# A change to a kernel

A Trainium2 kernel in raw Bass. Each change is traced through the code before it is run; then its result is given, and at the end why.

## The inputs

From the reference program:

~~~python
kernel_name = 'mk_audio_tower_d1_tok_audfeat1024_r4_fa134e'
~~~

The reference program's inputs, by name, type and shape:

~~~text
x: float32 [4, 512, 256]
L0_tok_general_token: float32 [1, 1, 256]
L0_tok_W_qkv: float32 [256, 768]
L0_tok_b_qkv: float32 [768]
L0_tok_W_proj: float32 [256, 256]
L0_tok_b_proj: float32 [256]
L0_tok_ln_g: float32 [256]
L0_tok_ln_b: float32 [256]
L0_attn_pos: float32 [511, 1, 256]
L0_attn_in_proj_weight: float32 [768, 256]
L0_attn_in_proj_bias: float32 [768]
L0_attn_pos_proj_weight: float32 [256, 256]
L0_attn_pos_proj_bias: float32 [256]
L0_attn_out_proj_weight: float32 [256, 256]
L0_attn_out_proj_bias: float32 [256]
L0_attn_r_w_bias: float32 [16, 16]
L0_attn_r_r_bias: float32 [16, 16]
L0_ffn_gate_w: float32 [32, 256]
L0_ffn_gate_bias: float32 [32]
L0_ffn_expert_gate: float32 [32, 128, 256]
L0_ffn_expert_up: float32 [32, 128, 256]
L0_ffn_expert_down: float32 [32, 256, 128]
L0_ffn_shared_gate: float32 [256, 256]
L0_ffn_shared_up: float32 [256, 256]
L0_ffn_shared_down: float32 [256, 256]
~~~

## The kernel

This version passes the check below. Parts that the changes do not touch are left out, as marked.

~~~python
from contextlib import ExitStack
import numpy as np
import concourse.bass as bass
from concourse import mybir
F32 = mybir.dt.float32
F32R = mybir.dt.float32r
ALU = mybir.AluOpType
ACT = mybir.ActivationFunctionType
AX_X = mybir.AxisListType.X
B, N, C, H = 4, 512, 256, 16
HD = C // H
L = N + 1
LP = 516
HALF = LP // 2
KC = C // 128
SCALE = float(HD) ** -0.5
EPS = 1e-5
NCH = 5
CH = 103
QSIZE = [CH] * 4 + [LP - 4 * CH]
KSIZE = [CH] * 4 + [L - 4 * CH]
PAIRS = H // 2
GROUPS = H // 4
TILES = B * NCH
T = B * L
REL = 2 * B - 1
QKVB = 3 * C + REL * H
# ... lines 28 to 34 left out
def f32(ap):
    return ap.bitcast(F32)
# ... lines 37 to 42 left out
            m = nc.tensor.matmul(out, a, b, start=first and i == 0, stop=last and i == n - 1)
            i += 1
    return m
def token_attention(nc, d, h0):
    with ExitStack() as ctx:
        def sb(name, shape, dt=F32):
            return ctx.enter_context(nc.sbuf_tensor("a_" + name, shape, dt))
        def sem(name):
            return ctx.enter_context(nc.semaphore("a_" + name))
        x = sb("x", [128, KC, B, LP])
# ... lines 53 to 63 stand in the diff
        wlo = sb("wlo", [128, KC, 2, PAIRS * 128], F32R)
        vhi = sb("vhi", [128, KC, C], F32R)
# ... lines 66 to 72 stand in the diff
        negm = sb("negm", [128, 4, NCH])
        mcols = sb("mcols", [128, 2, NCH, 128])
# ... lines 75 to 82 stand in the diff
        loaded = sem("loaded")
        gt_pe = sem("gt_pe")
        gt_dve = sem("gt_dve")
        gt_act = sem("gt_act")
        w_high = sem("w_high")
        w_low = sem("w_low")
        x_high = sem("x_high")
        x_low = sem("x_low")
        filled = [sem(f"filled{i}") for i in range(3)]
        freed = [sem(f"freed{i}") for i in range(3)]
# ... lines 93 to 104 stand in the diff
        for s in range(1, 5):
            if s == 1:
                order += [("V", s, i) for i in range(NCH)]
            order += [("X", s, 0), ("X", s, 1), ("P", s, 2), ("P", s, 3)]
            for i in range(20):
# ... lines 110 to 116 stand in the diff
        START = len(PRO)
        BODY = len(order) // 3
        at_body = {t: START + i for i, t in enumerate(order)}
        at_tail = {t: START + i for i, t in enumerate(tail)}
        class Use:
            def __init__(self, u, b=0):
                self.slot = u % 3
                self.tile = ring[self.slot]
                self.n = u // 3 + b * BODY
        def use(t, b, last):
            return Use((at_tail if last else at_body)[t], b)
        def consumed(eng, u):
            eng.wait_ge(freed[u.slot], u.n + 1)
        def fill_wait(pe, u, first=False):
            if not first:
                pe.wait_ge(freed[u.slot], u.n)
        with nc.Block() as block:
# ... lines 134 to 145 stand in the diff
            def _(pe):
                gp = ps_o[:, 0, :]
                pe.wait_ge(loaded, LOADED)
                for j in range(KC):
                    for k in range(KC):
                        m = nc.tensor.matmul(gp[:, j:j + 1], w_proj[:, k, 128 * j:128 * j + 128],
                                             cols[:, GT + k:GT + k + 1], start=k == 0, stop=k == KC - 1)
                m.then_inc(gt_pe, 1)
                pe.wait_ge(gt_dve, 1)
                for k in range(KC):
                    m = nc.tensor.matmul(gp[:, 2:3], mean_all[:], g[:, k:k + 1], start=k == 0, stop=k == KC - 1)
                m.then_inc(gt_pe, 1)
                pe.wait_ge(gt_dve, 3)
                for k in range(KC):
                    m = nc.tensor.matmul(gp[:, 3:4], mean_all[:], g[:, 4 + k:5 + k], start=k == 0, stop=k == KC - 1)
                m.then_inc(gt_pe, 1)
                def project(u, pair, qk, first=False):
                    fill_wait(pe, u, first)
                    c0 = pair * 128
                    for half in range(2):
                        hs = slice(half * HALF, half * HALF + HALF)
                        m = split_matmul(nc, u.tile[:, half, 0:HALF],
                                         [(whi[:, k, qk, c0:c0 + 128], wlo[:, k, qk, c0:c0 + 128]) for k in range(KC)],
                                         [(xhi[:, k, hs], xlo[:, k, hs]) for k in range(KC)])
                    m.then_inc(filled[u.slot], 1)
                def values(u, c):
                    fill_wait(pe, u)
                    ks = slice(c * CH, c * CH + KSIZE[c])
                    split_matmul(nc, u.tile[0:KSIZE[c], 0, 0:C],
# ... lines 175 to 189 stand in the diff
                    fill_wait(pe, u)
                    for c in range(NCH):
                        lo, hi = c * CH, c * CH + QSIZE[c]
                        for half in range(2):
                            a, z = max(lo, half * HALF), min(hi, half * HALF + HALF)
                            if a < z:
                                m = nc.tensor.matmul(u.tile[:, half, a - half * HALF:z - half * HALF],
                                                     mcols[0:QSIZE[c], pl, c, :], ident[0:QSIZE[c], a - lo:z - lo],
                                                     start=True, stop=True)
                    m.then_inc(filled[u.slot], 1)
                def key_scores(u, grp, i):
                    fill_wait(pe, u)
                    r, pair = head(grp, i % 4)
# ... lines 203 to 210 stand in the diff
                    for half in range(2):
                        for j in range(4):
                            if half == 0:
                                consumed(pe, use(("T", s, 4 * c + j), b, last))
                            m = nc.tensor.matmul(ps_o[32 * j:32 * j + 32, half, 0:HALF],
                                                 vaug[0:KSIZE[c], c, 4 * grp + j, :],
                                                 probs[0:KSIZE[c], (4 * c + j) % 8, half * HALF:half * HALF + HALF],
                                                 start=c == 0, stop=c == NCH - 1)
                    return m
                pe.wait_ge(w_high, 2)
                pe.wait_ge(w_low, 2)
                pe.wait_ge(x_high, 1)
                pe.wait_ge(x_low, 1)
                for u in range(4):
# ... lines 225 to 230 stand in the diff
                    project(Use(24 + i), 2, i)
                def batch(b, last):
                    for s in range(1, 5):
                        grp = s - 1
                        ahead = not (last and s == 4)
                        if s == 1:
                            for i in range(NCH):
                                values(use(("V", s, i), b, last), i)
                        pe.wait_ge(mcols_ready, b * 4 + s)
                        for i in range(2):
                            turn_max(use(("X", s, i), b, last), i)
                        if ahead:
                            for i in (2, 3):
                                project(use(("P", s, i), b, last), 2 * (s % 4) + 1, i % 2)
                        for i in range(2):
                            consumed(pe, use(("X", s, i), b, last))
                        if s == 1:
                            for i in range(NCH):
                                consumed(pe, use(("V", s, i), b, last))
                        for i in range(20):
                            key_scores(use(("T", s, i), b, last), grp, i)
                            if i % 4 == 3 and i >= 7:
                                if i == 7:
                                    pe.wait_ge(o_copied, b * 4 + s)
                                weigh_values(grp, i // 4 - 1, b, s, last)
                            if ahead:
                                if i == 0:
                                    for k in (2, 3):
                                        consumed(pe, use(("P", s, k), b, last))
                                row_scores(use(("M", s, i), b, last), s % 4, i)
                        weigh_values(grp, NCH - 1, b, s, last).then_inc(o_full, 1)
                        if ahead and not (last and s == 3):
                            if s == 3:
                                pe.wait_ge(x_high, b + 2)
                                pe.wait_ge(x_low, b + 2)
                            for i in range(2):
                                project(use(("P", s, i), b, last), 2 * ((s + 1) % 4), i)
# ... lines 268 to 284 stand in the diff
                batch(B - 1, True)
            @block.scalar
            def _(act):
                act.sem_inc(o_copied, 1)
                act.wait_ge(loaded, LOADED)
                nc.scalar.activation(whi[:], w_qk[:], ACT.Copy).then_inc(w_high, 1)
                nc.scalar.activation(vhi[:], w_v[:], ACT.Copy).then_inc(w_high, 1)
                act.wait_ge(gt_dve, 4)
                nc.scalar.activation(g[:, 8:9], g[:, 7:8], ACT.Sqrt).then_inc(gt_act, 1)
                def split_x(b):
                    nc.scalar.activation(xhi[:], x[:, :, bass.ds(b, 1), :].rearrange("p k b n -> p k (b n)"),
                                         ACT.Copy).then_inc(x_high, 1)
                def high_part(u, pair, qk):
                    act.wait_ge(filled[u.slot], u.n + 1)
                    cb = CB_QK + qk * PAIRS + pair
                    nc.scalar.activation(part[:, u.slot, :].rearrange("p (h n) -> p h n", h=2), u.tile[:, :, 0:HALF],
                                         ACT.Identity, bias=cols[:, cb:cb + 1],
                                         scale=cols[:, MASK + qk:MASK + qk + 1]).then_inc(part_ready, 1)
# ... lines 303 to 308 left out
                def batch(b, last):
                    for s in range(1, 5):
                        if not (last and s == 4):
                            for i in (2, 3):
                                high_part(use(("P", s, i), b, last), 2 * (s % 4) + 1, i % 2)
                        if s == 3 and not last:
                            split_x(b + 1)
                        for i in range(20):
                            u = use(("T", s, i), b, last)
                            act.wait_ge(filled[u.slot], u.n + 1)
                            sz = KSIZE[i // 4]
                            nc.scalar.activation(probs[0:sz, i % 8, :].rearrange("p (h n) -> p h n", h=2),
                                                 u.tile[0:sz, :, 0:HALF], ACT.Exp,
                                                 scale=SCALE).then_inc(freed[u.slot], 1)
                        act.wait_ge(o_full, b * 4 + s)
                        act.wait_ge(ctx_ready, b * 4 + s)
                        nc.scalar.activation(osb[:].rearrange("p (h n) -> p h n", h=2), ps_o[:, :, 0:HALF],
                                             ACT.Copy).then_inc(o_copied, 1)
# ... lines 327 to 332 stand in the diff
            @block.vector
            def _(dve):
                gp = ps_o[:, 0, :]
                def c_(i, n=1):
                    return cols[:, i:i + n]
                dve.sem_inc(ctx_ready, 1)
                dve.wait_ge(gt_pe, 1)
                nc.vector.tensor_tensor(g[:, 0:2], gp[:, 0:2], c_(B_P, 2), ALU.add).then_inc(gt_dve, 1)
                dve.wait_ge(gt_pe, 2)
                dve.wait_ge(gt_dve, 1)
                nc.vector.tensor_scalar(g[:, 2:4], g[:, 0:2], gp[:, 2:3], None, ALU.subtract).then_inc(gt_dve, 1)
                dve.wait_ge(gt_dve, 2)
                nc.vector.tensor_tensor(g[:, 4:6], g[:, 2:4], g[:, 2:4], ALU.mult).then_inc(gt_dve, 1)
                dve.wait_ge(gt_pe, 3)
                nc.vector.tensor_scalar(g[:, 7:8], gp[:, 3:4], EPS, None, ALU.add).then_inc(gt_dve, 1)
                dve.wait_ge(gt_act, 1)
                nc.vector.reciprocal(g[:, 9:10], g[:, 8:9]).then_inc(gt_dve, 1)
                dve.wait_ge(gt_dve, 5)
                nc.vector.scalar_tensor_tensor(g[:, 10:11], g[:, 9:10], g[:, 9:10], g[:, 7:8], ALU.mult,
                                               ALU.mult).then_inc(gt_dve, 1)
                dve.wait_ge(gt_dve, 6)
                nc.vector.tensor_scalar(g[:, 11:12], g[:, 10:11], -0.5, 1.5, ALU.mult, ALU.add).then_inc(gt_dve, 1)
                dve.wait_ge(gt_dve, 7)
                nc.vector.tensor_scalar(g[:, 12:14], g[:, 2:4], g[:, 9:10], g[:, 11:12], ALU.mult,
                                        ALU.mult).then_inc(gt_dve, 1)
                dve.wait_ge(gt_dve, 8)
                nc.vector.tensor_tensor(g[:, 14:16], g[:, 12:14], c_(LN_G, 2), ALU.mult).then_inc(gt_dve, 1)
                dve.wait_ge(gt_dve, 9)
                nc.vector.tensor_tensor(g[:, 16:18], g[:, 14:16], c_(LN_B, 2), ALU.add).then_inc(gt_x, 1)
                dve.wait_ge(gt_x, 1)
                for k in range(KC):
                    m = nc.vector.tensor_scalar(x[:, k, :, N], ident[:, 0:B], 0.0, g[:, 16 + k:17 + k],
                                                ALU.mult, ALU.add)
                m.then_inc(gt_dve, 1)
                dve.wait_ge(w_high, 2)
                nc.vector.tensor_tensor(wlo[:], w_qk[:], f32(whi[:]), ALU.subtract).then_inc(w_low, 1)
                nc.vector.tensor_tensor(vlo[:], w_v[:], f32(vhi[:]), ALU.subtract).then_inc(w_low, 1)
                def split_x(b):
                    dve.wait_ge(x_high, b + 1)
                    nc.vector.tensor_tensor(xlo[:], x[:, :, bass.ds(b, 1), :].rearrange("p k b n -> p k (b n)"),
                                            f32(xhi[:]), ALU.subtract).then_inc(x_low, 1)
# ... lines 374 to 383 stand in the diff
                    nc.vector.tensor_reduce(mx[0:sz, i % 4, i // 4:i // 4 + 1], u.tile[0:sz, :, 0:HALF],
                                            mybir.AxisListType.XY, ALU.max).then_inc(freed[u.slot], 1)
                    if i == 19:
                        consumed(dve, u)
                def negate(n):
                    nc.vector.tensor_scalar(negm[:], mx[:], -1.0, None, ALU.mult).then_inc(neg_done, 1)
                    dve.wait_ge(neg_done, n + 1)
                    nc.vector.tensor_copy(mhi[:], negm[:]).then_inc(high_done, 1)
                    dve.wait_ge(high_done, n + 1)
                    cols_of = mcols[:].rearrange("p l c (e r) -> p l e c r", e=2)
# ... lines 394 to 396 left out
                    nc.vector.tensor_tensor(cols_of[:, :, :, :, 49], neg4, hi4, ALU.subtract).then_inc(mcols_ready, 1)
# ... lines 398 to 408 left out
                def batch(b, last):
                    for s in range(1, 5):
                        ahead = not (last and s == 4)
                        if s == 1:
                            for c in range(NCH):
                                u = use(("V", s, c), b, last)
                                dve.wait_ge(filled[u.slot], u.n + 1)
                                nc.vector.tensor_tensor(
                                    vaug[0:KSIZE[c], c, :, 0:HD],
                                    u.tile[0:KSIZE[c], 0, 0:C].rearrange("p (h d) -> p h d", h=H),
                                    rows[0:KSIZE[c], 0, :].rearrange("p (h d) -> p h d", h=H),
                                    ALU.add).then_inc(freed[u.slot], 1)
# ... lines 421 to 427 stand in the diff
                                operand(use(("P", s, i), b, last), 2 * (s % 4) + 1, i % 2, b * 16 + 4 * s + i)
                        if s == 3 and not last:
                            split_x(b + 1)
                        if ahead:
                            for i in range(20):
                                maxima(use(("M", s, i), b, last), i)
                            negate(b * 4 + s)
                        if ahead and not (last and s == 3):
                            for i in range(2):
# ... lines 437 to 446 stand in the diff
                        nc.vector.tensor_tensor(h0[:, bass.ds(b * NCH + c, 1), :].rearrange("p t f -> p (t f)"),
                                                u.tile[0:CH, 0, 0:C], rows[0:CH, 1, :],
                                                ALU.add).then_inc(freed[u.slot], 1)
                with dve.Fori(0, B - 1) as b:
                    batch(b, False)
                batch(B - 1, True)
def relative_attention(nc, d, h0, route, y, xh, xl):
    with ExitStack() as ctx:
        def sb(name, shape, dt=F32):
            return ctx.enter_context(nc.sbuf_tensor("b_" + name, shape, dt))
        def sem(name):
            return ctx.enter_context(nc.semaphore("b_" + name))
# ... lines 459 to 472 left out
        ident = sb("ident", [128, 128])
# ... lines 474 to 527 left out
        ctx_ready = sem("ctx_ready")
# ... lines 529 to 549 left out
        with nc.Block() as block:
            @block.sync
            def _(sp):
                for dst, name in ((w_pos, "w_pos"), (pos, "pos"), (own, "own"), (small, "small"), (w_q, "w_q"),
                                  (ident, "ident"), (out_row, "out_row"), (gate_row, "gate_row"), (rw_row, "rw_row"),
                                  (w_out, "w_out"), (w_gate, "w_gate")):
                    sp.dma_start(dst[:], d[name]).then_inc(loaded, 16)
                sp.dma_start(w_in[:, :, 0:3 * C], d["w_in"]).then_inc(loaded, 16)
                sp.dma_start(in_rows[:, 0:3 * C], d["in_rows"]).then_inc(loaded, 16)
            LOADED = 13 * 16
            @block.tensor
            def _(pe):
                pe.wait_ge(loaded, LOADED)
# ... lines 563 to 578 left out
                def turn(b, n):
                    pe.wait_ge(xn_ready, n + 1)
                    pe.wait_ge(lo_ready, n - 1 + 2)
                    for k in range(KC):
                        m = nc.tensor.transpose(tp[b % 2][:, k * 128:k * 128 + CH], xn[:, b % 2, 128 * k:128 * k + 128],
                                                ident[0:CH, 0:CH])
# ... lines 585 to 594 left out
                with pe.Fori(0, NCH) as c:
# ... lines 596 to 600 left out
                    pe.wait_ge(ctx_ready, c + 1)
                    for b in range(B):
                        n = c * B + b
                        pe.wait_ge(c_copied, n - 1 + 2)
                        for k in range(KC):
                            m = nc.tensor.transpose(tp[b % 2][:, 256 + k * 128:256 + k * 128 + CH],
                                                    ctx_t[:, b, 128 * k:128 * k + 128], ident[0:CH, 0:CH])
# ... lines 608 to 614 left out
                with pe.Fori(0, NCH) as c:
                    for b in range(B):
# ... lines 617 to 621 left out
                        for k in range(KC):
                            nc.tensor.transpose(tp[b % 2][:, k * 128:k * 128 + CH], xn[:, b % 2, 128 * k:128 * k + 128],
                                                ident[0:CH, 0:CH])
                            m = nc.tensor.transpose(pq[b % 2][:, 0, k * 128:k * 128 + CH],
                                                    hs[:, b % 2, 128 * k:128 * k + 128], ident[0:CH, 0:CH])
# ... lines 627 to 633 left out
                for t in range(TILES):
                    if t % 4 == 0 and t >= 8:
                        pe.wait_ge(w_stored, t // 4 - 1)
                    m = nc.tensor.transpose(pq[t // 4 % 2][0:2 * E, 0, t % 4 * CH:t % 4 * CH + CH], w64[:, t, :],
                                            ident[0:CH, 0:CH])
# ... lines 639 to 641 left out
            def _(pool):
                with pool.Fori(0, NCH) as c:
                    pool.wait_ge(qkv_read, c * B + B + 2)
                    for t in (2, 3):
                        for s in range(B):
                            m = nc.gpsimd.tensor_tensor(prod[:, t, s, :], qkvb[:, t * QKVB:t * QKVB + C],
                                                        qkvb[:, s * QKVB + C:s * QKVB + 2 * C], ALU.mult)
                    m.then_inc(qk_done, 1)
                pool.wait_ge(h_done, TILES)
                with pool.Fori(0, NCH) as c:
                    for b in range(B):
                        n = c * B + b
                        pool.wait_ge(t2, n - 1 + 2)
                        nc.gpsimd.tensor_copy(hs[:, b % 2, :], h0[:, bass.ds(b * NCH + c, 1), :].rearrange(
                            "p t f -> p (t f)")).then_inc(h_copied, 1)
                        pool.wait_ge(x2lo, n + 1 + 2)
                        pos_ = b * NCH + c
# ... lines 659 to 663 left out
            def _(act):
                act.wait_ge(rel_ready, 2)
                nc.scalar.activation(inhi[:], w_in[:], ACT.Copy)
                nc.scalar.activation(ghi[:], w_gate[:], ACT.Copy).then_inc(setup_act, 1)
                act.wait_ge(stats_done, 1)
                nc.scalar.activation(stat[:, TMP, :], stat[:, VAR, :], ACT.Sqrt).then_inc(sq, 1)
                with act.Fori(0, NCH) as c:
                    for b in range(B):
# ... lines 672 to 674 left out
                        nc.scalar.activation(hT[:, b % 2, :, :],
                                             tp[b % 2][:, 0:256].rearrange("p (k n) -> p k n", k=KC)[:, :, 0:CH],
                                             ACT.Copy).then_inc(hi_ready, 1)
                    act.wait_ge(shifted, c + 1)
                    nc.scalar.activation(sc[:], sc[:], ACT.Exp, scale=SCALE).then_inc(expd, 1)
                    for b in range(B):
# ... lines 681 to 683 left out
                        nc.scalar.activation(cT[:, b % 2, :, :],
                                             tp[b % 2][:, 256:512].rearrange("p (k n) -> p k n", k=KC)[:, :, 0:CH],
                                             ACT.Copy).then_inc(c_copied, 1)
                act.wait_ge(stats_done, 2)
                nc.scalar.activation(stat[:, TMP, :], stat[:, VAR, :], ACT.Sqrt).then_inc(sq, 1)
                with act.Fori(0, NCH) as c:
                    for b in range(B):
# ... lines 691 to 696 left out
                        nc.scalar.activation(hT[:, b % 2, :, :], turned_x, ACT.Copy).then_inc(x2hi, 1)
                        nc.scalar.activation(y[:, :, bass.ds(b * NCH + c, 1), :].rearrange("p k t n -> p k (t n)"),
                                             turned_h, ACT.Copy).then_inc(y_copied, 1)
                        act.wait_ge(lg_full, n + 1 + 2)
                        nc.scalar.activation(lg[:, bass.ds(b * NCH + c, 1), :].rearrange("p t f -> p (t f)"),
                                             po[b % 2][0:CH, 0:E], ACT.Sigmoid).then_inc(lg_read, 1)
                for k in range(TILES // 4):
                    act.wait_ge(w_turned, k + 1)
                    nc.scalar.activation(route[:, k * BLKP:(k + 1) * BLKP], pq[k % 2][0:2 * E, 0, 0:BLKP],
                                         ACT.Copy).then_inc(w_stored, 1)
                act.wait_ge(w_stored, TILES // 4)
            @block.vector
            def _(dve):
# ... lines 710 to 715 left out
                for s_ in (lo_ready, qkv_read, h_half, x2lo, c_copied, y_copied, lg_read, qkv_full, out_full,
                           lg_full, x2_stored, t2):
                    dve.sem_inc(s_, 2)
                dve.wait_ge(loaded, LOADED)
                dve.wait_ge(setup_pe, 1)
                for k in range(KC):
                    link(V.tensor_scalar(posT[:, k, :], po[0][:, 8 * k:8 * k + REL], small[:, B_POS + k:B_POS + k + 1],
                                         None, ALU.add))
                    link(V.tensor_tensor(pblk[:, k, :].rearrange("p (r h) -> p r h", h=H),
                                         own[:, k, :].rearrange("p (r h) -> p r h", h=H),
                                         posT[:, k, :].unsqueeze(2).to_broadcast([128, REL, H]), ALU.mult))
# ... lines 727 to 738 left out
                V.tensor_tensor(glo[:], w_gate[:], f32(ghi[:]), ALU.subtract).then_inc(rel_ready, 1)
                def statistics(k):
# ... lines 741 to 750 left out
                    V.scalar_tensor_tensor(stat[:, VAR, :], stat[:, TMP2, :], 1.0 / C, stat[:, TMP, :], ALU.mult,
                                           ALU.add).then_inc(stats_done, 1)
# ... lines 753 to 758 left out
                def normalise(b, c):
                    t = b * NCH + c
                    V.tensor_scalar(xn[:, b % 2, :], h0[:, bass.ds(t, 1), :].rearrange("p t f -> p (t f)"),
                                    stat[:, MEAN, bass.ds(t, 1)], stat[:, RSTD, bass.ds(t, 1)],
                                    ALU.subtract, ALU.mult).then_inc(xn_ready, 1)
                statistics(1)
                qk = qkvb[:, 0:B * QKVB].rearrange("p (t f) -> p t f", t=B)
# ... lines 766 to 768 left out
                with dve.Fori(0, NCH) as c:
# ... lines 770 to 774 left out
                    def low(b):
                        n = c * B + b
                        dve.wait_ge(hi_ready, n + 1)
                        V.tensor_tensor(hTl[:, b % 2, :, :],
                                        tp[b % 2][:, 0:256].rearrange("p (k n) -> p k n", k=KC)[:, :, 0:CH],
                                        f32(hT[:, b % 2, :, :]), ALU.subtract).then_inc(lo_ready, 1)
                    def bias(b):
# ... lines 782 to 784 left out
                        V.tensor_tensor(qk[:, b, 512:QKVB], pq[b % 2][0:CH, 1, 0:QKVB - 512],
                                        in_rows[0:CH, 512:QKVB], ALU.add).then_inc(qkv_read, 1)
# ... lines 787 to 806 left out
                    V.tensor_tensor(sc[:].rearrange("p t (s h) -> p t s h", h=H),
                                    sc[:].rearrange("p t (s h) -> p t s h", h=H),
                                    m1[:].unsqueeze(2).to_broadcast([CH, B, B, H]), ALU.subtract).then_inc(shifted, 1)
# ... lines 810 to 823 left out
                    V.tensor_tensor(ctx_t[:], prod[:, :, 0, :], prod[:, :, 1, :], ALU.add).then_inc(ctx_ready, 1)
                    for b in range(B):
# ... lines 826 to 829 left out
                        V.tensor_tensor(hs[:, b % 2, :], po[b % 2][0:CH, 0:C], out_row[0:CH, :],
                                        ALU.add).then_inc(h_half, 1)
                        dve.wait_ge(h_half, n + 1 + 2)
                        V.tensor_tensor(hb, hb, hs[:, b % 2, :], ALU.add).then_inc(h_done, 1)
# ... lines 834 to 838 left out
                with dve.Fori(0, NCH) as c:
                    for b in range(B):
                        n = c * B + b
                        t = b * NCH + c
                        dve.wait_ge(t2, n - 1 + 2)
                        V.tensor_scalar(xn[:, b % 2, :], h0[:, bass.ds(t, 1), :].rearrange("p t f -> p (t f)"),
                                        stat[:, MEAN, bass.ds(t, 1)], stat[:, RSTD, bass.ds(t, 1)],
                                        ALU.subtract, ALU.mult).then_inc(x2_ready, 1)
                        dve.wait_ge(x2hi, n + 1)
                        V.tensor_tensor(hTl[:, b % 2, :, :],
                                        tp[b % 2][:, 0:256].rearrange("p (k n) -> p k n", k=KC)[:, :, 0:CH],
                                        f32(hT[:, b % 2, :, :]), ALU.subtract).then_inc(x2lo, 1)
                dve.wait_ge(lg_read, TILES + 2)
                link(V.tensor_tensor(choice[:], lg[:], gate_row[0:CH, :].unsqueeze(1).to_broadcast([CH, TILES, E]),
                                     ALU.add))
# ... lines 854 to 857 left out
                link(V.tensor_tensor(gs[:], top[:, :, :, 0], top[:, :, :, 1], ALU.add))
                link(V.memset(rank[:], 0.0))
                for i in range(1, EGROUPS):
                    link(V.tensor_tensor(beat[:, :, 0:EGROUPS - i], gs[:, :, 0:EGROUPS - i], gs[:, :, i:EGROUPS],
                                         ALU.is_ge))
                    link(V.tensor_tensor(rank[:, :, i:EGROUPS], rank[:, :, i:EGROUPS], beat[:, :, 0:EGROUPS - i],
                                         ALU.add))
                    link(V.tensor_scalar(beat[:, :, 0:EGROUPS - i], beat[:, :, 0:EGROUPS - i], -1.0, 1.0,
                                         ALU.mult, ALU.add))
                    link(V.tensor_tensor(rank[:, :, 0:EGROUPS - i], rank[:, :, 0:EGROUPS - i],
                                         beat[:, :, 0:EGROUPS - i], ALU.add))
                link(V.tensor_scalar(beat[:], rank[:], KGROUPS - 0.5, None, ALU.is_lt))
                link(V.tensor_tensor(masked[:].rearrange("p t (g e) -> p (t g) e", e=GE),
                                     choice[:].rearrange("p t (g e) -> p (t g) e", e=GE),
                                     beat[:].rearrange("p t g -> p (t g)").unsqueeze(2).to_broadcast(
                                         [CH, TILES * EGROUPS, GE]), ALU.mult))
# ... lines 874 to 880 left out
                link(V.tensor_tensor(left[:], left[:], lg[:], ALU.mult))
                link(V.tensor_reduce(gsum[:, :, 0:1], left[:], AX_X, ALU.add))
                link(V.tensor_scalar(gsum[:, :, 0:1], gsum[:, :, 0:1], 1e-20, None, ALU.add))
                link(V.reciprocal(gsum[:, :, 1:2], gsum[:, :, 0:1]))
                link(V.tensor_tensor(left[:], left[:], gsum[:, :, 1:2].to_broadcast([CH, TILES, E]), ALU.mult))
                link(V.tensor_scalar(left[:], left[:], ROUTED_SCALING, None, ALU.mult))
                link(V.tensor_copy(whi_r[:], left[:]))
                link(V.tensor_copy(w64[:, :, 0:E], f32(whi_r[:])))
                V.tensor_tensor(w64[:, :, E:2 * E], left[:], f32(whi_r[:]), ALU.subtract).then_inc(routed, 1)
BLKP = 4 * CH
TP = B * NCH * CH
NB = TP // BLKP
WU = 3 * KC * INNER
def experts(nc, d, route, y, xh, xl, out):
    with ExitStack() as ctx:
        def sb(name, shape, dt=F32):
            return ctx.enter_context(nc.sbuf_tensor("e_" + name, shape, dt))
        def sem(name):
            return ctx.enter_context(nc.semaphore("e_" + name))
# ... lines 900 to 929 left out
        with nc.Block() as block:
# ... lines 931 to 947 left out
            def weights(slot, u, kind, k):
                a = u * WU + kind * KC * INNER + k * INNER
                return wh[:, slot, a:a + INNER], wl[:, slot, a:a + INNER]
            @block.gpsimd
            def _(pool):
                for i, (n, _) in enumerate(groups):
                    pool.wait_ge(w_high, i + 1)
                    s = i % 2
                    nc.gpsimd.tensor_tensor(wl[:, s, 0:n * WU], stage[:, s, 0:n * WU], f32(wh[:, s, 0:n * WU]),
                                            ALU.subtract).then_inc(w_low, 1)
            @block.tensor
            def _(pe):
                def up(i, u, nb, n):
                    _, e0 = groups[i]
                    slot = u % 2
                    pe.wait_ge(h_ready, n - 1 + 2)
                    xs = [(xv(xh, k, nb), xv(xl, k, nb)) for k in range(KC)]
                    for kind in range(2):
                        m = split_matmul(nc, ps[slot][kind][:, 0:BLKP],
                                         [weights(i % 2, u, kind, k) for k in range(KC)], xs)
                    if e0 is not None:
                        m = nc.tensor.matmul(ps[slot][2][:, 0:BLKP], sel[:, e0 + u, :],
                                             route[:, bass.ds(nb * BLKP, BLKP)], start=True, stop=True)
                    m.then_inc(up_full, 1)
                def down(i, u, nb, n):
                    slot = u % 2
# ... lines 974 to 977 left out
                    for k in range(KC):
                        m = split_matmul(nc, ps_y[k][:, 0:BLKP], [weights(i % 2, u, 2, k)],
                                         [(hh[:, slot, :], hl[:, slot, :])], first=u == 0, last=last)
                    m.then_inc(down_done, 1)
                pe.sem_inc(down_done, 2)
# ... lines 983 to 1003 left out
            def _(act):
                act.wait_ge(sel_loaded, 16)
                nc.scalar.activation(sel[:], sel_in[:], ACT.Copy).then_inc(sel_ready, 1)
                def split_weights(i):
# ... lines 1008 to 1011 left out
                    nc.scalar.activation(wh[:, i % 2, 0:n * WU], stage[:, i % 2, 0:n * WU], ACT.Copy).then_inc(w_high, 1)
                def silu(slot, n):
                    act.wait_ge(up_full, n + 1)
                    nc.scalar.activation(sg[:, slot, :], ps[slot][0][:, 0:BLKP], ACT.Silu).then_inc(silu_done, 1)
# ... lines 1016 to 1018 left out
                for i, (U, _) in enumerate(groups):
                    def block_of(nb, final):
                        for u in range(U):
# ... lines 1022 to 1026 left out
                            nc.scalar.activation(hh[:, u % 2, :], hv[:, u % 2, :], ACT.Copy).then_inc(high_done, 1)
# ... lines 1028 to 1034 left out
            def _(dve):
                V = nc.vector
                dve.sem_inc(h_ready, 2)
                dve.sem_inc(low_done, 1)
                dve.sem_inc(y_added, 1)
                def multiply(shared, slot, n, first=False):
# ... lines 1041 to 1043 left out
                    if shared:
                        V.tensor_tensor(hv[:, slot, :], sg[:, slot, :], ps[slot][1][:, 0:BLKP],
                                        ALU.mult).then_inc(h_ready, 1)
                        return
                    V.tensor_tensor(su[:, slot, :], sg[:, slot, :], ps[slot][1][:, 0:BLKP],
                                    ALU.mult).then_inc(mul_done, 1)
                    dve.wait_ge(mul_done, n + 1 - base[1])
                    V.tensor_tensor(hv[:, slot, :], su[:, slot, :], ps[slot][2][:, 0:BLKP],
                                    ALU.mult).then_inc(h_ready, 1)
                def add_y(i, nb, count):
                    dve.wait_ge(down_done, count + 2)
                    for k in range(KC):
                        part = y[:, k].rearrange("p t n -> p (t n)")[:, bass.ds(nb * BLKP, BLKP)]
                        m = V.tensor_tensor(part, part, ps_y[k][:, 0:BLKP], ALU.add)
                    m.then_inc(y_added, 1)
                multiply(True, 0, 0, first=True)
                for i, (U, e0) in enumerate(groups):
                    def block_of(nb, end):
                        for u in range(U):
# ... lines 1063 to 1068 left out
                            V.tensor_tensor(hl[:, u % 2, :], hv[:, u % 2, :], f32(hh[:, u % 2, :]),
                                            ALU.subtract).then_inc(low_done, 1)
# ... lines 1071 to 1076 left out
        def sb(name, shape, dt=F32):
            return ctx.enter_context(nc.sbuf_tensor(name, shape, dt))
# ... lines 1079 to 1086 left out
def kernel(**inputs):
    import numpy as _np
# ... lines 1089 to 1091 left out
    v = {k: _np.asarray(a) for k, a in inputs.items()}
    f = _np.float32
    dt = v["x"].dtype
    def fold(a):
        return a.reshape(KC, 128, -1).transpose(1, 0, 2)
    def col(a):
        return a.reshape(KC, 128).T
    def row(a):
        return _np.broadcast_to(a, (128, a.shape[0]))
    a = {}
    xt = v["x"].transpose(2, 0, 1)
    xt = _np.concatenate([xt, xt[:, :, 0:LP - N]], axis=2)
    a["xt"] = xt.reshape(KC, 128, B, LP).transpose(1, 0, 2, 3)
    wqkv, bqkv = v["L0_tok_W_qkv"], v["L0_tok_b_qkv"]
    wqk = _np.zeros((C, 2, PAIRS, 2, 4, HD), dt)
    bqk = _np.zeros((2, PAIRS, 2, 4, HD), dt)
    for s in range(3):
        wqk[:, :, :, :, s] = wqkv[:, 0:2 * C].reshape(C, 2, PAIRS, 2, HD)
        bqk[:, :, :, s] = bqkv[0:2 * C].reshape(2, PAIRS, 2, HD)
    low = (2, 1)
    mbqk = _np.zeros_like(bqk)
    mask = _np.zeros((2, 4, HD, 2), dt)
    for i in range(2):
        mbqk[i, :, :, low[i]] = bqk[i, :, :, low[i]]
        mask[:, low[i], :, i] = 1
    bqk[1, :, :, 3] = 1
# ... lines 1118 to 1126 stand in the diff
    cols[:, 32:34] = mask.reshape(128, 2)
    cols[:, 34:36] = col(v["L0_tok_b_proj"])
    cols[:, 36:38] = col(v["L0_tok_ln_g"])
    cols[:, 38:40] = col(v["L0_tok_ln_b"])
    cols[:, 40:42] = col(v["L0_tok_general_token"].reshape(C))
# ... lines 1132 to 1141 stand in the diff
    a["w_in"] = fold(w_in.T)
    a["w_q"] = fold(w_in[0:C])
    a["w_pos"] = fold(v["L0_attn_pos_proj_weight"].T)
    a["w_out"] = fold(v["L0_attn_out_proj_weight"].T)
    a["w_gate"] = fold(v["L0_ffn_gate_w"].T)
    a["pos"] = fold(v["L0_attn_pos"][0:REL, 0].T)
    own = _np.zeros((H, HD, REL, H), f)
    for h in range(H):
        own[h, :, :, h] = 1
    a["own"] = fold(own.reshape(C, REL * H))
    small = _np.zeros((128, 16), dt)
    small[:, 0:2] = col(v["L0_attn_pos_proj_bias"])
    small[:, 2:4] = col(b_in[0:C])
    small[:, 4:6] = col(v["L0_attn_r_r_bias"].reshape(C))
    a["small"] = small
    a["in_rows"] = row(b_in)
    a["rw_row"] = row(v["L0_attn_r_w_bias"].reshape(C))
    a["out_row"] = row(v["L0_attn_out_proj_bias"])
    a["gate_row"] = row(v["L0_ffn_gate_bias"])
    def unit(wg, wu, wd):
        return _np.concatenate([fold(wg.T).reshape(128, -1), fold(wu.T).reshape(128, -1), wd.T], axis=1)
    units = [unit(v["L0_ffn_shared_gate"][i:i + INNER], v["L0_ffn_shared_up"][i:i + INNER],
                  v["L0_ffn_shared_down"][:, i:i + INNER]) for i in (0, INNER)]
    units += [_np.zeros_like(units[0])] * (UNITS - 2)
    units += [unit(v["L0_ffn_expert_gate"][e], v["L0_ffn_expert_up"][e], v["L0_ffn_expert_down"][e])
              for e in range(E)]
    a["w_exp"] = _np.stack(units).reshape(-1, UNITS, 128, WU).transpose(0, 2, 1, 3).reshape(-1, 128, UNITS * WU)
    sel = _np.zeros((2, E, E, 128), f)
    for e in range(E):
        sel[:, e, e] = 1
    a["sel"] = sel.reshape(2 * E, E, 128)
    nc = _bacc.Bacc("TRN2", target_bir_lowering=False, num_devices=1)
    arrays, d = {}, {}
    for name, arr in a.items():
        arr = _np.ascontiguousarray(arr)
# ... lines 1177 to 1181 left out
    res = r.results[0]["out"].reshape(C, B, NCH * CH)[:, :, 0:L]
    return _np.ascontiguousarray(res.transpose(1, 2, 0))
~~~

## The check

Each version is built for the chip and then run in the instruction-level simulator with its race detector on. The run must end, and the outputs must be finite and agree with the reference within bounds. A version can fail by a data race, a semaphore race, a deadlock, NaN or inf, wrong values, a read of memory that it has not written, or a refusal by the build. The simulator fills memory that was never written with NaN and refuses most reads of bytes that still belong to an earlier tile.

## Change 1, to the kernel above

~~~diff
--- before.py
+++ after.py
@@ -53,11 +53,9 @@
         w_qk = sb("w_qk", [128, KC, 2, PAIRS * 128])
         w_v = sb("w_v", [128, KC, C])
         w_proj = sb("w_proj", [128, KC, C])
-        w_ctx = sb("w_ctx", [128, GROUPS, C])
         cols = sb("cols", [128, 64])
         rows = sb("rows", [128, 2, C])
         ident = sb("ident", [128, 128])
-        sum_rows = sb("sum_rows", [128, 128])
         mean_all = sb("mean_all", [128, 128])
         B_QK, CB_QK, MASK, B_P, LN_G, LN_B, GT = 0, 16, 32, 34, 36, 38, 40
         whi = sb("whi", [128, KC, 2, PAIRS * 128], F32R)
@@ -66,7 +64,8 @@
         vlo = sb("vlo", [128, KC, C], F32R)
         xhi = sb("xhi", [128, KC, LP], F32R)
         xlo = sb("xlo", [128, KC, LP], F32R)
-        opnd = sb("opnd", [128, 2, PAIRS, LP], F32R)
+        q_op = sb("q_op", [128, PAIRS, LP], F32R)
+        k_op = sb("k_op", [128, 2, PAIRS, LP], F32R)
         part = sb("part", [128, 3, LP], F32R)
         vaug = sb("vaug", [CH, NCH, H, 2 * HD])
         mx = sb("mx", [128, 4, NCH])
@@ -75,8 +74,9 @@
         mhi = sb("mhi", [128, 4, NCH], F32R)
         probs = sb("probs", [CH, 8, LP])
         osb = sb("osb", [128, LP])
-        rsum = sb("rsum", [128, LP])
-        ctxt = sb("ctxt", [128, GROUPS, LP])
+        rsum = sb("rsum", [CH, NCH, 4])
+        ctok = sb("ctok", [CH, NCH, C])
+        ctxt = sb("ctxt", [128, NCH, KC, CH])
         g = sb("g", [128, 32])
         ring = [ctx.enter_context(nc.psum_tensor(f"a_ring{i}", [128, 2, 512], F32)) for i in range(3)]
         ps_o = ctx.enter_context(nc.psum_tensor("a_ps_o", [128, 2, 512], F32))
@@ -93,12 +93,14 @@
         part_ready = sem("part_ready")
         gt_x = sem("gt_x")
         zero_mx = sem("zero_mx")
+        k_zeroed = sem("k_zeroed")
         neg_done = sem("neg_done")
         high_done = sem("high_done")
         mcols_ready = sem("mcols_ready")
         o_full = sem("o_full")
         o_copied = sem("o_copied")
         ctx_ready = sem("ctx_ready")
+        recip_done = sem("recip_done")
         zeroed = sem("zeroed")
         PRO = [("P", 0), ("P", 1), ("P", 2), ("P", 3)] + [("M", i) for i in range(20)] + [("P", 0), ("P", 1)]
         order = []
@@ -110,7 +112,7 @@
                 order += [("T", s, i), ("M", s, i)]
             order += [("P", s, 0), ("P", s, 1), ("S", s, 0)]
             if s == 4:
-                order += [("O", s, i) for i in range(NCH)]
+                order += [("C", s, i) for i in range(3)] + [("O", s, i) for i in range(NCH)]
         tail = [t for t in order if not (
             (t[0] == "P" and (t[1] == 4 or (t[1] == 3 and t[2] < 2))) or (t[0] == "M" and t[1] == 4))]
         assert len(order) % 3 == 0
@@ -134,12 +136,16 @@
             @block.sync
             def _(sp):
                 for dst, src in ((x, d["xt"]), (w_proj, d["w_proj"]), (cols, d["cols"]), (rows, d["rows"]),
-                                 (ident, d["ident"]), (sum_rows, d["sum_rows"]), (mean_all, d["mean_all"]),
-                                 (w_qk, d["w_qk"]), (w_v, d["w_v"]), (w_ctx, d["w_ctx"])):
+                                 (ident, d["ident"]), (mean_all, d["mean_all"]),
+                                 (w_qk, d["w_qk"]), (w_v, d["w_v"])):
                     sp.dma_start(dst[:], src).then_inc(loaded, 16)
-            LOADED = 160
+            LOADED = 128
             @block.gpsimd
             def _(pool):
+                nc.gpsimd.memset(f32(k_op[64:128, 0]), 0.0).then_inc(k_zeroed, 1)
+                pool.wait_ge(k_zeroed, 1)
+                nc.gpsimd.memset(f32(k_op[0:64, 1]), 0.0).then_inc(k_zeroed, 1)
+                pool.wait_ge(k_zeroed, 2)
                 nc.gpsimd.memset(mcols[:], 0.0).then_inc(zeroed, 1)
                 nc.gpsimd.memset(vaug[:], 1.0).then_inc(zeroed, 1)
             @block.tensor
@@ -175,15 +181,15 @@
                                  [(xhi[:, k, ks], xlo[:, k, ks]) for k in range(KC)],
                                  [(vhi[:, k, :], vlo[:, k, :]) for k in range(KC)]).then_inc(filled[u.slot], 1)
                 def head(grp, j):
-                    return 64 * (j % 2), 2 * grp + j // 2
+                    return j % 2, 2 * grp + j // 2
                 def row_scores(u, grp, i, first=False):
                     fill_wait(pe, u, first)
                     r, pair = head(grp, i % 4)
                     c = i // 4
                     for half in range(2):
                         m = nc.tensor.matmul(u.tile[0:QSIZE[c], half, 0:HALF],
-                                             opnd[r:r + 64, 0, pair, c * CH:c * CH + QSIZE[c]],
-                                             opnd[r:r + 64, 1, pair, half * HALF:half * HALF + HALF],
+                                             q_op[:, pair, c * CH:c * CH + QSIZE[c]],
+                                             k_op[:, r, pair, half * HALF:half * HALF + HALF],
                                              start=True, stop=True)
                     m.then_inc(filled[u.slot], 1)
                 def turn_max(u, pl):
@@ -203,8 +209,8 @@
                     c = i // 4
                     for half in range(2):
                         m = nc.tensor.matmul(u.tile[0:KSIZE[c], half, 0:HALF],
-                                             opnd[r:r + 64, 1, pair, c * CH:c * CH + KSIZE[c]],
-                                             opnd[r:r + 64, 0, pair, half * HALF:half * HALF + HALF],
+                                             k_op[:, r, pair, c * CH:c * CH + KSIZE[c]],
+                                             q_op[:, pair, half * HALF:half * HALF + HALF],
                                              start=True, stop=True)
                     m.then_inc(filled[u.slot], 1)
                 def weigh_values(grp, c, b, s, last):
@@ -225,6 +231,7 @@
                     project(Use(u), u // 2, u % 2, first=u < 3)
                 for u in range(4):
                     consumed(pe, Use(u))
+                pe.wait_ge(k_zeroed, 2)
                 for i in range(20):
                     row_scores(Use(4 + i), 0, i)
                 for i in range(2):
@@ -268,17 +275,28 @@
                         u = use(("S", s, 0), b, last)
                         fill_wait(pe, u)
                         pe.wait_ge(o_copied, b * 4 + s + 1)
-                        for half in range(2):
-                            m = nc.tensor.matmul(u.tile[:, half, 0:HALF], sum_rows[:],
-                                                 osb[:, half * HALF:half * HALF + HALF], start=True, stop=True)
+                        chunks = u.tile[:].rearrange("p a (c x) -> p (a c) x", x=128)
+                        for c in range(NCH):
+                            m = nc.tensor.transpose(chunks[0:CH, c, :], osb[:, c * CH:c * CH + CH], ident[:])
                         m.then_inc(filled[u.slot], 1)
                     pe.wait_ge(ctx_ready, b * 4 + 5)
+                    for i in range(3):
+                        u = use(("C", 4, i), b, last)
+                        fill_wait(pe, u)
+                        for c in range(2 * i, min(2 * i + 2, NCH)):
+                            for k in range(KC):
+                                at = (c % 2 * KC + k) * 128
+                                m = nc.tensor.transpose(u.tile[:, 0, at:at + CH], ctok[:, c, k * 128:k * 128 + 128],
+                                                        ident[0:CH, 0:CH])
+                        m.then_inc(filled[u.slot], 1)
                     for c in range(NCH):
+                        if c % 2 == 0:
+                            consumed(pe, use(("C", 4, c // 2), b, last))
                         u = use(("O", 4, c), b, last)
                         fill_wait(pe, u)
-                        for grp in range(GROUPS):
-                            m = nc.tensor.matmul(u.tile[0:CH, 0, 0:C], ctxt[:, grp, c * CH:c * CH + CH],
-                                                 w_ctx[:, grp, :], start=grp == 0, stop=grp == GROUPS - 1)
+                        for k in range(KC):
+                            m = nc.tensor.matmul(u.tile[0:CH, 0, 0:C], ctxt[:, c, k, :], w_proj[:, k, :],
+                                                 start=k == 0, stop=k == KC - 1)
                         m.then_inc(filled[u.slot], 1)
                 with pe.Fori(0, B - 1) as b:
                     batch(b, False)
@@ -327,6 +345,13 @@
                         if not last or s < 3:
                             for i in range(2):
                                 high_part(use(("P", s, i), b, last), 2 * ((s + 1) % 4), i)
+                    for i in range(3):
+                        u = use(("C", 4, i), b, last)
+                        n = min(2, NCH - 2 * i)
+                        act.wait_ge(filled[u.slot], u.n + 1)
+                        nc.scalar.activation(ctxt[:, 2 * i:2 * i + n].rearrange("p c k n -> p (c k) n"),
+                                             u.tile[:, 0, :].rearrange("p (c n) -> p c n", n=128)[:, 0:n * KC, 0:CH],
+                                             ACT.Copy).then_inc(freed[u.slot], 1)
                 with act.Fori(0, B - 1) as b:
                     batch(b, False)
                 batch(B - 1, True)
@@ -374,10 +399,14 @@
                 def operand(u, pair, qk, n):
                     dve.wait_ge(part_ready, n + 1)
                     cb = B_QK + qk * PAIRS + pair
-                    nc.vector.scalar_tensor_tensor(
-                        opnd[:, qk, pair, :].rearrange("p (h n) -> p h n", h=2), u.tile[:, :, 0:HALF],
-                        cols[:, cb:cb + 1], f32(part[:, u.slot, :]).rearrange("p (h n) -> p h n", h=2),
-                        ALU.add, ALU.subtract).then_inc(freed[u.slot], 1)
+                    parts = [(q_op[:, pair, :], 0, 128)] if qk == 0 else \
+                        [(k_op[64 * e:64 * e + 64, e, pair, :], 64 * e, 64 * e + 64) for e in range(2)]
+                    for dst, lo, hi in parts:
+                        m = nc.vector.scalar_tensor_tensor(
+                            dst.rearrange("p (h n) -> p h n", h=2), u.tile[lo:hi, :, 0:HALF],
+                            cols[lo:hi, cb:cb + 1], f32(part[lo:hi, u.slot, :]).rearrange("p (h n) -> p h n", h=2),
+                            ALU.add, ALU.subtract)
+                    m.then_inc(freed[u.slot], 1)
                 def maxima(u, i):
                     sz = QSIZE[i // 4]
                     dve.wait_ge(filled[u.slot], u.n + 1)
@@ -421,7 +450,7 @@
                         for i in range(2):
                             u = use(("X", s, i), b, last)
                             dve.wait_ge(filled[u.slot], u.n + 1)
-                            q = opnd[:, 0, 2 * (s - 1) + i, :].rearrange("p (h n) -> p h n", h=2)
+                            q = q_op[:, 2 * (s - 1) + i, :].rearrange("p (h n) -> p h n", h=2)
                             nc.vector.tensor_tensor(q, f32(q), u.tile[:, :, 0:HALF], ALU.add).then_inc(freed[u.slot], 1)
                         if ahead:
                             for i in (2, 3):
@@ -437,10 +466,14 @@
                                 operand(use(("P", s, i), b, last), 2 * ((s + 1) % 4), i, b * 16 + 4 * s + 4 + i)
                         u = use(("S", s, 0), b, last)
                         dve.wait_ge(filled[u.slot], u.n + 1)
-                        nc.vector.reciprocal(rsum[:].rearrange("p (h n) -> p h n", h=2),
-                                             u.tile[:, :, 0:HALF]).then_inc(freed[u.slot], 1)
+                        heads = u.tile[:].rearrange("p a (c j x) -> p (a c) j x", c=4, j=4)[0:CH, 0:NCH]
+                        nc.vector.reciprocal(rsum[:], heads[:, :, :, HD]).then_inc(recip_done, 1)
+                        dve.wait_ge(recip_done, b * 4 + s)
+                        nc.vector.tensor_tensor(
+                            ctok[:, :, 64 * (s - 1):64 * s].rearrange("p c (j x) -> p c j x", j=4), heads[:, :, :, 0:HD],
+                            rsum[:].unsqueeze(3).to_broadcast([CH, NCH, 4, HD]), ALU.mult).then_inc(freed[u.slot], 1)
                         consumed(dve, u)
-                        nc.vector.tensor_tensor(ctxt[:, s - 1, :], osb[:], rsum[:], ALU.mult).then_inc(ctx_ready, 1)
+                        dve.sem_inc(ctx_ready, 1)
                     for c in range(NCH):
                         u = use(("O", 4, c), b, last)
                         dve.wait_ge(filled[u.slot], u.n + 1)
@@ -1118,9 +1151,6 @@
     a["w_qk"] = fold(wqk.reshape(C, -1)).reshape(128, KC, 2, PAIRS * 128)
     a["w_v"] = fold(wqkv[:, 2 * C:])
     a["w_proj"] = fold(v["L0_tok_W_proj"])
-    wc = _np.zeros((GROUPS, 4, 2, HD, C), dt)
-    wc[:, :, 0] = v["L0_tok_W_proj"].reshape(GROUPS, 4, HD, C)
-    a["w_ctx"] = wc.reshape(GROUPS, 128, C).transpose(1, 0, 2)
     cols = _np.zeros((128, 64), dt)
     cols[:, 0:16] = bqk.reshape(16, 128).T
     cols[:, 16:32] = mbqk.reshape(16, 128).T
@@ -1132,10 +1162,6 @@
     a["cols"] = cols
     a["rows"] = _np.stack([row(bqkv[2 * C:]), row(v["L0_tok_b_proj"])], axis=1)
     a["ident"] = _np.eye(128, dtype=f)
-    sums = _np.zeros((4, 2 * HD, 4, 2 * HD), f)
-    for j in range(4):
-        sums[j, HD, j, :] = 1
-    a["sum_rows"] = sums.reshape(128, 128)
     a["mean_all"] = _np.full((128, 128), 1.0 / C, f)
     w_in = v["L0_attn_in_proj_weight"]
     b_in = v["L0_attn_in_proj_bias"]
~~~

### Trace

1. Hunks in order.
- Buffers: `w_ctx`, `sum_rows` removed; `opnd` split into `q_op` [128, 8, 516] and `k_op` [128, 2, 8, 516], F32R; `rsum` [103, 5, 4], `ctok` [103, 5, 256], `ctxt` [128, 5, 2, 103].
- Semaphores `k_zeroed`, `recip_done` added.
- `order` gains three "C" uses of the PSUM ring at s == 4.
- Loads: eight DMAs, `LOADED = 128`.
- Pool: two memsets of `k_op` halves through `f32`.
- `head`, `row_scores`, `key_scores`: 128-row operands from `q_op` and `k_op`.
- PE prologue waits `k_zeroed >= 2`.
- PE: "S" becomes five transposes of `osb`; "C" transposes `ctok`; "O" uses `ctxt` and `w_proj`.
- ACT: three copies of "C" tiles into `ctxt`.
- DVE: `operand` writes `q_op` or two halves of `k_op`; the X add targets `q_op`; the S step writes `rsum`, `ctok`, then `dve.sem_inc(ctx_ready, 1)`.
- Host: `w_ctx`, `sum_rows` dropped.

2. Ring counts. Each s holds 2 X + 2 P + 40 + 2 P + 1 S = 47 uses, 188 in all; with 5 V and 5 O, 198; with 3 C, 201 = 3 × 67, so the assert holds and BODY = 67. START = 26. S(4) is index 192, use 218, slot 2, n = 72. C0..C2 are uses 219..221: slots 0, 1, 2, n = 73. O0..O4 are 222..226: slots 0, 1, 2, 0, 1. Each C use has one `filled` increment (PE) and one `freed` increment (ACT). The `tail` filter drops only P and M, so C stays in the last batch. `8 × 16 = 128` matches `LOADED`.

3. SBUF per partition, in bytes: x 16512, w_qk 16384, w_v 2048, w_proj 2048, cols 256, rows 2048, ident 512, mean_all 512, whi 16384, wlo 16384, vhi 2048, vlo 2048, xhi 4128, xlo 4128, q_op 16512, k_op 33024, part 6192, vaug 10240, mx/negm/mhi 240, mcols 5120, probs 16512, osb 2064, rsum 80, ctok 5120, ctxt 4120, g 128: 184,792. `h0`, if [CH, 20, 256], adds 20,480: 205,272, about 7.4 KiB under about 212,800. The outer allocations (lines 1079 to 1086) are left out, so the full total cannot be formed. Net growth is 17,032 bytes.

4. Zeroing `k_op`. Pool writes `k_op[64:128, 0]` and `k_op[0:64, 1]`. DVE `operand` writes `k_op[0:64, 0, pair]` and `k_op[64:128, 1, pair]`: disjoint bytes, so do they need an order? No shared byte exists. The first PE read is in `row_scores(Use(4 + i), 0, i)`, after `pe.wait_ge(k_zeroed, 2)`. Both halves of `k_op[:, r, pair]` are written before that: pairs 0 and 1 by uses 0..3, waited by `consumed(pe, Use(u))`. With r = 1 the upper 64 rows carry head 1's keys and the lower are zero, so the 128-row product equals the old 64-row one. The memsets write F32R memory through an fp32 view; the Trainium skill does not say whether the build accepts that for a float32r matmul operand, and this stays open as a build risk.

5. `operand` with two instructions. `freed` rides on the second only. The Trainium skill, page "PSUM — Partial Sum Buffer", states that the VectorE queue is strict FIFO. The two write partitions 0:64 and 64:128 and neither reads the other's output. SBUF inputs `cols[lo:hi]` and `part[lo:hi]` start on the same partition. The kept `for k in range(KC)` loop writing `x[:, k, :, N]` relies on a last-instruction increment too; here the FIFO statement is what covers the first half.

6. S transposes. `chunks` is [128, 8, 128]; c = 0..3 fill bank 0 of the tile, c = 4 columns 0..127 of bank 1. Input columns reach 4 × 103 + 103 = 515 ≤ 516, all written by ACT's copy of both halves. `pe.wait_ge(o_copied, b * 4 + s + 1)` orders the read. `heads[0:103, 0:5]` covers only transposed bytes. Column 32j + 16 is the first ones column of `vaug` (memset 1.0), the softmax sum, as `sums[j, HD, j, :]` selected before.

7. `recip_done`. One increment per s: 1 at b = 0, s = 1; 7 at b = 1, s = 3; 16 at b = 3, s = 4; each equals `b * 4 + s`. The next reciprocal overwrites `rsum` after `consumed(dve, u)` has seen the multiply complete. Group s − 1 holds heads 4(s − 1)..4(s − 1)+3, so `ctok[:, :, 64 * (s - 1):64 * s]` is channel h × 16 + d, the row order of `w_proj`.

8. `ctx_ready` and `osb`. The increment is now a sequencer operation; does it fire too early? The page "PSUM — Partial Sum Buffer" warns that such an increment is no completion signal by itself. Here `consumed(dve, u)` precedes it and waits for the `freed` increment attached to the multiply. Value is 1 initially, b × 4 + s + 1 after step s. ACT overwrites `osb` after `act.wait_ge(ctx_ready, b * 4 + s)`, the previous step's value; that follows the multiply, which followed `filled` from the transposes that read `osb`. PE's `ctx_ready >= b * 4 + 5` follows all four multiplies, each waited in turn.

9. C uses. For i = 0, 1: at = 0, 128, 256, 384, ending at 487 ≤ 512, one bank. For i = 2: c = 4 only, at = 0, 128. ACT reads `[:, 0:n * KC, 0:CH]`: four blocks, then two, exactly the written ones, into `ctxt[:, 2i:2i+n]` in (c k) order. C2 on slot 2 waits `freed[2] >= 73`, given by S(4)'s multiply. In batch b + 1, DVE rewrites `ctok` at s = 1 after `filled` of S(1), which PE issues after the C transposes; the Trainium skill, page "TensorE: Matmul & The Clock Gate", states matmuls complete in program order.

10. O uses. c = 0 waits C0, c = 2 waits C1, c = 4 waits C2; c = 1 and 3 read blocks already waited. O1 reuses C1's slot: `fill_wait` needs `freed[1] >= 74`, ACT's copy of C1. O2 likewise waits C2. Can ACT be stuck before the C copies? Its last waits at s = 4 are `o_full`, `ctx_ready >= b*4+4` and `filled` of P(4, 0..1), all produced before PE reaches S(4). Next batch's `ctxt` overwrite waits `filled` of its C0, after the O matmuls in PE order. `ctxt[:, c, k, :]` is [128, 103] against `w_proj[:, k, :]` [128, 256], both fp32, output [103, 256].

11. Removed blocks. The old multiply read `osb`; its guard on ACT is replaced as in step 8. The host names `w_ctx` and `sum_rows` vanish with their DMAs.

12. Weighing. No certain fault appears. Open risks are build-side: SBUF growth against unseen allocations, and the fp32 memset into F32R `k_op`. The riskiest new access is ACT's overwrite of `osb` and PE's read of `ctok` behind the bare `dve.sem_inc(ctx_ready, 1)`, closed by `consumed(dve, u)` just before it. The forecast is a pass.

Verdict before the run: it passes the check (chance of passing: 72 in 100).

### Result

The version passed the check.

## Why change 1 passed

A near version failed with a data race:

~~~text
RaceCondition: Serialization hazard (Pool instruction with Q7 core 0 writing SBUF partitions 64-79 then Pool instruction with Q7 core 4 writing SBUF partitions 64-79): the earlier instruction is Pool instruction #5 and engine Pool is only synchronized with Pool instructions through #4 when the current instruction issues; two Q7 cores both reading, or both writing, the same 16 SBUF partitions at the same time can corrupt data and hang the Pool engine (seen on trn2 hardware). Make the Pool engine wait for the earlier instruction's completion before it issues the current one.
Earlier instruction:
[cut]
~~~

From that version to this one:

~~~diff
--- before.py
+++ after.py
@@ -144,5 +144,7 @@
             def _(pool):
                 nc.gpsimd.memset(f32(k_op[64:128, 0]), 0.0).then_inc(k_zeroed, 1)
+                pool.wait_ge(k_zeroed, 1)
                 nc.gpsimd.memset(f32(k_op[0:64, 1]), 0.0).then_inc(k_zeroed, 1)
+                pool.wait_ge(k_zeroed, 2)
                 nc.gpsimd.memset(mcols[:], 0.0).then_inc(zeroed, 1)
                 nc.gpsimd.memset(vaug[:], 1.0).then_inc(zeroed, 1)
~~~

The most fragile place is the Pool block, where the change puts two half-height memsets of `k_op` ahead of two that start at partition 0 and reach past partition 79. The deciding rule comes from the message: two Q7 cores writing the same 16 SBUF partitions at the same time can corrupt data and hang the Pool engine. Cores are counted from the operand's start partition.

The memset of `k_op[64:128, 0]` starts at partition 64, so core 0 writes partitions 64-79. The memsets of `mcols[:]` and `vaug[:]` start at partition 0, so core 4 writes 64-79. The message names cores and partitions, not tensors; the earlier instruction is the first `k_op` memset, the only one of the four that starts at partition 64, and the later is one of these two, of which `mcols` is issued first. The Trainium skill, page "GPSIMD Engine Reference", states that a core starts its next Pool instruction while others may still be writing the previous one.

The near version lacked both Pool waits. `pool.wait_ge(k_zeroed, 1)` holds every later Pool instruction until that first memset completes, which closes the reported pair. `pool.wait_ge(k_zeroed, 2)` holds the last two memsets behind `k_op[0:64, 1]`; a version lacking only this wait is not run. The `mcols` and `vaug` memsets need no wait between them, since both start at partition 0 and each partition keeps its core.

The simulator pass settles nothing about the chip.

The trace in hindsight. The forecast was right, but by reasons that missed the decisive lines. Step 4 closed the memsets with "No shared byte exists", comparing Pool only with DVE and PE. It never examined `pool.wait_ge(k_zeroed, 1)` or `pool.wait_ge(k_zeroed, 2)`, and step 12 named another access as riskiest. Steps 2, 7, 8 and 10 recount correctly and carried the forecast. Step 3 holds one false number: net SBUF growth is 10,904 bytes per partition, not 17,032 (16,512 more for the operands and 5,120 for `ctok`, less 1,984 for `rsum`, 4,136 for `ctxt`, 4,096 for `w_ctx` and 512 for `sum_rows`); its total of 184,792 is right. The result settles both open doubts: the SBUF total fits, and the build accepts the fp32 memset into F32R `k_op`. Step 3 rested on left-out allocations and a guessed `h0` shape.

To carry over. When a change adds Pool compute instructions whose operands start on different partitions, map cores to partitions from each operand's start, and check for a completion wait wherever two different cores write the same 16 partitions, even in different tensors.
